# A change to a kernel

A Trainium2 kernel in raw Bass. Each change is traced through the code before it is run; then its result is given, and at the end why.

## The inputs

From the reference program:

~~~python
kernel_name = 'mk_seq_postln_d1_jaxref_r4_f234b4'
~~~

The reference program's inputs, by name, type and shape:

~~~text
L0_attn_x: float32 [16, 1024, 256]
L0_attn_W_in: float32 [1024, 256]
L0_attn_b_in: float32 [1024]
L0_attn_W_conv: float32 [512, 1, 4]
L0_attn_b_conv: float32 [512]
L0_attn_W_x: float32 [544, 512]
L0_attn_b_x: float32 [544]
L0_attn_W_out: float32 [256, 512]
L0_attn_b_out: float32 [256]
L0_attn_A_log: float32 [512, 16]
L0_attn_D: float32 [512]
L0_ffn_cn_w1: float32 [256, 256]
L0_ffn_cn_b1: float32 [256]
L0_ffn_cn_w2: float32 [256, 128]
L0_ffn_cn_b2: float32 [128]
L0_ffn_cn_w3: float32 [128, 64]
L0_ffn_cn_b3: float32 [64]
L0_ffn_cn_w4: float32 [64, 1]
L0_ffn_cn_b4: float32 [1]
L0_ffn_gc_w1: float32 [256, 128]
L0_ffn_gc_b1: float32 [128]
L0_ffn_gc_w2: float32 [128, 64]
L0_ffn_gc_b2: float32 [64]
L0_ffn_gc_w3: float32 [64, 1]
L0_ffn_gc_b3: float32 [1]
L0_ffn_adaptive_range: float32 [1]
~~~

## The kernel

This version passes the check below. Parts that the changes do not touch are left out, as marked.

~~~python
from contextlib import ExitStack
import concourse.bass as bass
from concourse import mybir
ALU = mybir.AluOpType
ACT = mybir.ActivationFunctionType
F32 = mybir.dt.float32
P = 128
BATCH, SEQ, DM = 16, 1024, 256
DI, NS, TAPS = 512, 16, 4
L = 512
DC = DI // P
EPS = 1e-5
LN_EXP = "natural_log_exp_and_others"
GELU_TANH = "gelu_and_others"
SILU = "silu_and_others"
CLAMP = 16.0
QUAD = 4
GROUP = P // QUAD
QT = SEQ // QUAD
PHASE = NS // QUAD
PERIOD = DC * QUAD * PHASE
UNITS = BATCH * PERIOD
FIRST, END = -PERIOD, UNITS + 76
WORK = 7
COPIES = 3
POOL_AT = (0, 5, 6, 8, 9, 12, 16, 17, 23, 25, 28, 34, 41, 42, 46, 48, 53, 56, 57, 60, 61, 62)
POOL_LAG = 2
REDUCE_LAG = 3
W_COLS = {}
# ... lines 30 to 34 left out
W_TOTAL = _at
V_COLS = {}
# ... lines 37 to 42 left out
V_TOTAL = _at
X_AT = (0, 0, 19, 25, 38, 39, 45, 47)
V_AT = (2, 5, 28, 28, 42, 41, 51, 51)
RES_AT = (0, 1, 27, 27, 39, 39, 48, 49)
BC_AT = 53
DELTA_AT = (7, 7, 2, 7)
O_AT = (4, 10, 11, 12)
T_AT = (15, 15, 16, 17)
CYCLES = 3
F_PER = 9
CYCLE_AT = (16, 30, 44)
F_AT = (0, 1, 2, 3, 4, 4, 6, 7, 7)
G_AT = (17, 19, 22)
E_AT = (57, 58, 58, 59)
X_TAKE = 3
RES_TAKE = 3
BC_TAKE = 3
DELTA_TAKE, DELTA_MAX, U_LAG = 3, 3, 6
O_STATS, O_RS, O_NORM = 3, 5, 4
T_TAKE = 2
GELU1_AT, GELU2_AT, GELU3_AT, GELU4_AT, TANH_AT = 3, 5, 7, 9, 9
MULT_AT, UPD_AT = 9, 12
DST_AT, UST_AT = (10, 7, 8, 10), (12, 7, 3, 12)
DLD_AT, ULD_AT = (12, 13, 16, 21), (12, 12, 17, 22)
SLD, YST = -2, 2
YGLD_AT = (3, 6, 9, 10)
RESST_AT = (11, 37, 48, 52)
X1ST_AT = (13, 17)
RELOAD_AT, XRES_AT = 56, 60
OUT_AT = (68, 67)
XFEAT_AT = 48
BCST_AT = 53
LB_AT, LC_AT = (57, 58, 61, 60), (62, 63, 63, 63)
SILU_AT = (9, 32, 45, 55)
def by_pool(u):
    return u % PERIOD in POOL_AT
_dve, _pool = [0], [0]
for _u in range(UNITS):
    _dve.append(_dve[-1] + (not by_pool(_u)))
    _pool.append(_pool[-1] + by_pool(_u))
def dve_products(u):
    return _dve[u + 1]
def pool_products(u):
    return _pool[u + 1]
def reduced_at(t):
    first, last = t - t % PHASE, t - t % PHASE + PHASE - 1
    return [u for u in range(first, t + 1) if t == (min(u + REDUCE_LAG, last) if by_pool(u) else u)]
REDUCED = {}
# ... lines 91 to 93 left out
def phase_reduced(g):
    return max(REDUCED[u] for u in range(PHASE * g, PHASE * g + PHASE))
def cycle_position(c, i):
    return CYCLE_AT[c] + F_AT[i]
def batch_at(t, position):
    f, rest = divmod(t - position, PERIOD)
    return f if rest == 0 and 0 <= f < BATCH else None
def block_at(t, table):
    for ahead in range(3):
        m = t // (4 * PHASE) + 1 - ahead
        if 0 <= m < BATCH * DC and t == 4 * PHASE * (m - 1) + table[(m - 1) % DC]:
            return m
    return None
def side_tasks(t):
    period, q = t // PERIOD, t % PERIOD
    tasks = []
    for f, pos in ((period - 2, q + PERIOD), (period - 1, q)):
        if 0 <= f < BATCH:
            tasks += [("o", f, n) for n in range(4) if O_AT[n] == pos]
            tasks += [("t", f, n) for n in range(4) if T_AT[n] == pos]
            tasks += [("f", f, F_PER * c + n) for c in range(CYCLES) for n in range(F_PER)
                      if cycle_position(c, n) == pos]
            tasks += [("g", f, n) for n in range(3) if G_AT[n] == pos]
            tasks += [("e", f, n) for n in range(4) if E_AT[n] == pos]
    block = t // (4 * PHASE) + 1
    if 0 <= block < BATCH * DC:
        for half in range(2):
            if t % (4 * PHASE) == DELTA_AT[(block - 1) % 4] + half:
                tasks.append(("d", block // DC, 2 * (block % DC) + half))
    nb = period + 1
    if nb < BATCH:
        tasks += [("x", nb, n) for n in range(8) if X_AT[n] == q]
        tasks += [("v", nb, n) for n in range(8) if V_AT[n] == q]
        tasks += [("r", nb, n) for n in range(8) if RES_AT[n] == q]
        if q == BC_AT:
            tasks.append(("c", nb, 0))
    return tasks
BANKS = 3
HOLD = {"x": 2, "v": 3, "r": 2, "d": 3, "c": 2, "o": 3, "t": 2, "g": 2, "e": 3}
HOLD_F = (3, 2, 3, 2, 3, 2, 2, 3, 3)
def assign_banks():
    until, had = [FIRST] * BANKS, [None] * BANKS
    bank_of, before = {}, {}
    for t in range(FIRST, END):
        for task in side_tasks(t):
            kind, _, n = task
            k = until.index(min(until))
            bank_of[task], before[task] = k, had[k]
            until[k] = max(until[k], t) + (HOLD_F[n % F_PER] if kind == "f" else HOLD[kind])
            had[k] = task
    return bank_of, before
BANK_OF, BEFORE = assign_banks()
def build(nc, x, xT, weights, vectors, out):
    x1_dram = nc.dram_tensor("x1_scratch", [BATCH, SEQ, DM], F32, kind="Internal").ap()
    bc_dram = nc.dram_tensor("bc_scratch", [2 * NS, SEQ], F32, kind="Internal").ap()
    res_dram = nc.dram_tensor("res_scratch", [2, DC, QUAD, QUAD, GROUP, QT], F32, kind="Internal").ap()
    y_dram = nc.dram_tensor("y_scratch", [2, DC, QUAD, QUAD, GROUP, QT], F32, kind="Internal").ap()
    d_dram = nc.dram_tensor("delta_scratch", [2, P, SEQ], F32, kind="Internal").ap()
    u_dram = nc.dram_tensor("u_scratch", [2, P, SEQ], F32, kind="Internal").ap()
    with ExitStack() as ctx:
        def sb(name, shape):
            return ctx.enter_context(nc.sbuf_tensor(name, shape, F32))
        def psum(name, shape):
            return ctx.enter_context(nc.psum_tensor(name, shape, F32))
        def sem(name):
            return ctx.enter_context(nc.semaphore(name))
# ... lines 160 to 162 left out
        xi = sb("xi", [P, 2, DC, SEQ])
        s_std = sb("s_std", [P, SEQ])
# ... lines 165 to 171 left out
        work = sb("work", [P, WORK, SEQ])
        yg = sb("yg", [P, 2, DC, QT])
        oT = sb("oT", [P, 2, SEQ])
        big = sb("big", [P, 2, SEQ])
# ... lines 176 to 190 left out
        def w(name, k, n, rows=slice(0, P)):
            a, _ = W_COLS[name]
            return w_all[rows, a:a + k * n].rearrange("p (k n) -> p k n", k=k)
        def v(name, c=0, rows=P):
            a, _ = V_COLS[name]
            return v_all[0:rows, a + c:a + c + 1]
        def vs(name):
            a, e = V_COLS[name]
            return v_all[:, a:e]
        w_in, w_x, w_out = w("in", 2, 2 * DI), w("x", 4, DI + 2 * NS), w("out", 4, DM)
        w1, w2, w3 = w("w1", 2, 256), w("w2", 2, 128), w("w3", 1, 64)
        w4 = (w("w4", 1, P, slice(0, 64)), w("w4", 1, P, slice(64, P)))
        g1, g2, g3 = w("g1", 2, 128), w("g2", 1, 64), w("g3", 1, P, slice(0, 64))
        eye, fold, b_out = vs("eye"), vs("fold"), vs("b_out")
        x1 = big[:, :, :].rearrange("p m t -> p (m t)").rearrange("p (k c) -> p k c", c=DM)
        x_res = oT[:, :, :].rearrange("p m t -> p (m t)").rearrange("p (k c) -> p k c", c=DM)
        mid, h3 = big[:, 0, :], big[:, 1, 0:L]
        u, bc_rows = soft, soft[:, 0:QT]
        da = psum("da", [P, 2, SEQ])
        y_sum = psum("y_sum", [P, L])
        banks = psum("banks", [P, BANKS, L])
        w_in_sem = sem("in_weights_loaded")
        w_rest_sem = sem("other_weights_loaded")
        v_in_sem = sem("vectors_loaded")
        xf_in = sem("x_feat_loaded")
        xr_in = sem("x_res_loaded")
        dq_in = [sem(f"delta_copied{i}") for i in range(COPIES)]
        uq_in = [sem(f"u_copied{i}") for i in range(COPIES)]
        b_in_ = [sem(f"b_loaded{i}") for i in range(PHASE)]
        c_in_ = [sem(f"c_loaded{i}") for i in range(PHASE)]
        bc_stored = sem("bc_stored")
        res_stored = sem("res_stored")
        d_stored, u_stored = sem("delta_stored"), sem("u_stored")
        sq_in = [sem(f"s_quad_loaded{i}") for i in range(2)]
        y_stored = [sem(f"y_stored{i}") for i in range(2)]
        yg_in = [sem(f"yg_loaded{i}") for i in range(2)]
        x1_stored = [sem(f"x1_stored{i}") for i in range(2)]
        re_in = sem("residual_loaded")
        out_done = [sem(f"out_stored{i}") for i in range(2)]
        act_setup = sem("act_setup")
        pool_setup = sem("pool_setup")
        x_ready, x_taken, conv_ready, xi_ready = sem("x_ready"), sem("x_taken"), sem("conv_ready"), sem("xi_ready")
        r_ready, r_taken, res_ready = sem("r_ready"), sem("r_taken"), sem("res_ready")
        d_ready, soft_step, soft_done = sem("d_ready"), sem("soft_step"), sem("soft_done")
        delta_ready, u_ready = sem("delta_ready"), sem("u_ready")
        c_ready, c_taken = sem("bc_ready"), sem("bc_taken")
        da_ready, dbx_ready, scanned = sem("da_ready"), sem("dbx_ready"), sem("scanned")
        prod_dve, prod_pool = sem("products_by_vector"), sem("products_by_gpsimd")
        reduced, gated = sem("units_reduced"), sem("gated")
        o_ready, o_stat, o_mv, o_log, o_rstd, o_norm = (
            sem("o_" + n) for n in ("ready", "stat", "mv", "log", "rstd", "norm"))
# ... lines 242 to 248 left out
        def couplings(t):
            period, q = t // PERIOD, t % PERIOD
            return [(f, pos) for f, pos in ((period - 2, q + PERIOD), (period - 1, q)) if 0 <= f < BATCH]
        def prepared(t):
            nb = t // PERIOD + 1
            return (nb, t % PERIOD) if nb < BATCH else (None, None)
        def delta_at(t, lag):
            for half in range(2):
                s = t - lag - half
                m = s // (4 * PHASE) + 1
                if 0 <= m < BATCH * DC and s % (4 * PHASE) == DELTA_AT[(m - 1) % 4]:
                    return m, half
            return None, None
        @block.sync
        def _(sp):
            def load_x_feat(b):
                sp.dma_start(x_feat[:, :, :], xT[b].rearrange("(k p) t -> p k t", p=P)).then_inc(xf_in, 16)
            def store_delta(m):
                sp.wait_ge(delta_ready, 2 * m + 2)
                if m >= 2:
                    for g in range(QUAD * (m - 2), QUAD * (m - 1)):
                        sp.wait_ge(dq_in[g % COPIES], 16 * (g // COPIES + 1))
                sp.dma_start(d_dram[m % 2], delta[:, :]).then_inc(d_stored, 16)
            def store_u(m):
                sp.wait_ge(u_ready, m + 1)
                if m >= 2:
                    for g in range(QUAD * (m - 2), QUAD * (m - 1)):
                        sp.wait_ge(uq_in[g % COPIES], 16 * (g // COPIES + 1))
                sp.dma_start(u_dram[m % 2], u[:, :]).then_inc(u_stored, 16)
            def load_delta(g):
                c, slot, m = g % QUAD, g % COPIES, g // QUAD
                sp.wait_ge(d_stored, 16 * (m + 1))
                if g >= COPIES:
                    sp.wait_ge(da_ready, PHASE * (g - COPIES) + PHASE)
                sp.dma_start(delta_q[:, slot, :], d_dram[m % 2, GROUP * c:GROUP * c + GROUP, :].unsqueeze(1)
                             .broadcast_to([GROUP, QUAD, SEQ])).then_inc(dq_in[slot], 16)
            def load_u(g):
                c, slot, m = g % QUAD, g % COPIES, g // QUAD
                sp.wait_ge(u_stored, 16 * (m + 1))
                if g >= COPIES:
                    sp.wait_ge(dbx_ready, PHASE * (g - COPIES) + PHASE)
                sp.dma_start(u_q[:, slot, :], u_dram[m % 2, GROUP * c:GROUP * c + GROUP, :].unsqueeze(1)
                             .broadcast_to([GROUP, QUAD, SEQ])).then_inc(uq_in[slot], 16)
            def load_s_quad(pair):
                b, m, c, slot = pair // 8, (pair // 2) % DC, 2 * (pair % 2), pair % 2
                if pair >= 2:
                    sp.wait_ge(y_stored[slot], 16 * (pair // 2))
                sp.wait_ge(res_stored, 64 * (DC * b + m + 1))
                sp.dma_start(s_quad[:, slot, :, :], res_dram[b % 2, m, c:c + 2].rearrange("c k p t -> (k p) c t")) \
                  .then_inc(sq_in[slot], 16)
            def store_y(pair):
                b, m, c, slot = pair // 8, (pair // 2) % DC, 2 * (pair % 2), pair % 2
                sp.wait_ge(gated, pair + 1)
                if b >= 2 and pair % 8 == 0:
                    for i in range(2):
                        sp.wait_ge(yg_in[i], 128 * (b - 1))
                sp.dma_start(y_dram[b % 2, m, c:c + 2].rearrange("c k p t -> (k p) c t"), s_quad[:, slot, :, :]) \
                  .then_inc(y_stored[slot], 16)
            def load_yg(f, n):
                i = 4 * f + n
                for slot in range(2):
                    sp.wait_ge(y_stored[slot], 16 * 4 * (f + 1))
                if i >= 2:
                    sp.wait_ge(o_ready, i - 1)
                for c in range(QUAD):
                    sp.dma_start(yg[GROUP * c:GROUP * c + GROUP, n % 2, :, :],
                                 y_dram[f % 2, :, c, n].rearrange("m p t -> p m t")).then_inc(yg_in[n % 2], 16)
            def load_rows(j, tile, first, signal):
                sp.dma_start(tile[:, j, :], bc_dram[first + QUAD * j:first + QUAD * j + QUAD, :].unsqueeze(0)
                             .broadcast_to([GROUP, QUAD, SEQ])).then_inc(signal[j], 16)
            def load_b(nb, j):
                sp.wait_ge(bc_stored, 64 * (nb + 1))
                if nb:
                    sp.wait_ge(dbx_ready, PERIOD * nb - PHASE + j + 1)
                load_rows(j, b_quad, 0, b_in_)
            def load_c(nb, j):
                sp.wait_ge(bc_stored, 64 * (nb + 1))
                if nb:
                    end = PERIOD * nb - PHASE + j
                    if by_pool(end):
                        sp.wait_ge(prod_pool, pool_products(end))
                    else:
                        sp.wait_ge(prod_dve, dve_products(end))
                load_rows(j, c_quad, NS, c_in_)
            sp.dma_start(v_all[:, :], vectors).then_inc(v_in_sem, 16)
            load_x_feat(0)
            first = W_COLS["x"][0]
            sp.dma_start(w_all[:, 0:first], weights[:, 0:first]).then_inc(w_in_sem, 16)
            sp.dma_start(w_all[:, first:], weights[:, first:]).then_inc(w_rest_sem, 16)
            for t in range(FIRST, END):
                ahead = t + PERIOD
# ... lines 340 to 362 left out
                        sp.wait_ge(x1_stored[h], 16 * (f + 1))
                    sp.wait_ge(updated, CYCLES * f + CYCLES)
                    sp.dma_start(x1, x1_dram[f].rearrange("(k p) c -> p k c", p=P)).then_inc(re_in, 16)
                for h in range(2):
                    if (f := batch_at(t - PERIOD, OUT_AT[h])) is not None:
                        sp.wait_ge(e_norm, 4 * f + 2 * h + 2)
                        sp.dma_start(out[f, h * L:(h + 1) * L, :].rearrange("(k p) c -> p k c", p=P),
                                     x1[:, 4 * h:4 * h + 4, :]).then_inc(out_done[h], 16)
                if (f := batch_at(t, XRES_AT)) is not None:
                    if f:
                        sp.wait_ge(e_ready, 4 * f)
                    sp.dma_start(x_res, x[f].rearrange("(k p) c -> p k c", p=P)).then_inc(xr_in, 16)
                for n in range(DC):
                    if (nb := batch_at(ahead, RESST_AT[n])) is not None:
                        sp.wait_ge(res_ready, DC * nb + n + 1)
                        for c in range(QUAD):
                            sp.dma_start(res_dram[nb % 2, n, c].rearrange("k p t -> p k t"),
                                         s_std[GROUP * c:GROUP * c + GROUP, :].rearrange("p (k t) -> p k t", k=QUAD)) \
                              .then_inc(res_stored, 16)
                if (nb := batch_at(ahead, XFEAT_AT)) is not None and nb + 1 < BATCH:
                    sp.wait_ge(r_ready, 8 * nb + 8)
                    load_x_feat(nb + 1)
                if (nb := batch_at(ahead, BCST_AT)) is not None:
                    for j in range(PHASE):
                        if nb:
                            sp.wait_ge(c_in_[j], 16 * nb)
                            sp.wait_ge(b_in_[j], 16 * nb)
                    sp.wait_ge(c_taken, nb + 1)
                    for k in range(QUAD):
                        sp.dma_start(bc_dram[:, QT * k:QT * k + QT], bc_rows[GROUP * k:GROUP * k + GROUP, :]) \
                          .then_inc(bc_stored, 16)
                for j in range(PHASE):
                    if (nb := batch_at(ahead, LB_AT[j])) is not None:
                        load_b(nb, j)
                    if (nb := batch_at(ahead, LC_AT[j])) is not None:
                        load_c(nb, j)
            for h in range(2):
                sp.wait_ge(out_done[h], BATCH * 16)
                sp.wait_ge(x1_stored[h], BATCH * 16)
            sp.wait_ge(bc_stored, BATCH * 64)
            sp.wait_ge(res_stored, BATCH * DC * 64)
        @block.tensor
        def _(pe):
            def await_bank(task):
                kind, f, n = task
                if kind == "x":
                    pe.wait_ge(x_taken, 8 * f + n + 1)
                elif kind == "v":
                    pe.wait_ge(xi_ready, 8 * f + n + 1)
                elif kind == "r":
                    pe.wait_ge(r_taken, 8 * f + n + 1)
                elif kind == "d":
                    pe.wait_ge(delta_ready, 2 * DC * f + n + 1)
                elif kind == "c":
                    pe.wait_ge(c_taken, f + 1)
                elif kind == "o":
                    pe.wait_ge(o_norm, 4 * f + n + 1)
                elif kind == "t":
                    pe.wait_ge(t_taken, 4 * f + n + 1)
                elif kind == "g":
                    pe.wait_ge(g_taken, 3 * f + n + 1)
                elif kind == "e":
                    pe.wait_ge(e_norm, 4 * f + n + 1)
                elif n % F_PER < 7:
                    pe.wait_ge(f_taken, 7 * (CYCLES * f + n // F_PER) + n % F_PER + 1)
                else:
                    pe.wait_ge(f_prod, 2 * (CYCLES * f + n // F_PER) + n % F_PER - 6)
            def prepare(kind, nb, n, bank):
# ... lines 431 to 438 left out
                elif kind == "v":
                    m, half = n // 2, 1 - n % 2
                    pe.wait_ge(x_taken, 8 * nb + 2 * m + 2)
                    for k in (3, 2, 1, 0):
                        s = TAPS - 1 - k
                        to = s if half == 0 else 0
                        mm = pe.matmul(banks[:, bank, to:], taps[:, m, k, :],
                                       xi[:, nb % 2, m, half * L + to - s:half * L + L - s], start=k == 3, stop=k == 0)
                    mm.then_inc(conv_ready, 1)
                elif kind == "r":
                    m, half = n // 2, n % 2
                    for k in range(2):
                        mm = pe.matmul(banks[:, bank, :], w_in[:, k, DI + m * P:DI + m * P + P],
                                       x_feat[:, k, half * L:half * L + L], start=k == 0, stop=k == 1)
                    mm.then_inc(r_ready, 1)
                elif kind == "d":
                    m, half = n // 2, n % 2
                    pe.wait_ge(xi_ready, 8 * nb + 8)
                    for k in range(4):
                        mm = pe.matmul(banks[:, bank, :], w_x[:, k, m * P:m * P + P],
                                       xi[:, nb % 2, k, half * L:half * L + L], start=k == 0, stop=k == 3)
                    mm.then_inc(d_ready, 1)
                else:
                    pe.wait_ge(xi_ready, 8 * nb + 8)
                    for k in range(4):
                        for i in range(QUAD):
# ... lines 465 to 467 left out
            def couple(kind, f, n, bank):
# ... lines 469 to 512 left out
                else:
# ... lines 514 to 530 left out
                    elif i == 6:
                        pe.wait_ge(f_taken, 7 * cycle + 6)
                        for half in range(2):
                            mm = pe.matmul(shared[64 * half:64 * half + 64, :], w3[:, 0, :],
                                           mid[:, half * L:half * L + L], start=True, stop=True)
                    else:
                        half = i - 7
                        pe.wait_ge(f_taken, 7 * cycle + 7)
                        mm = pe.matmul(shared, w4[half][:, 0, :], h3[64 * half:64 * half + 64, :],
                                       start=True, stop=True)
                    mm.then_inc(f_ready, 1)
            pe.wait_ge(v_in_sem, 16)
            pe.wait_ge(w_in_sem, 16)
            pe.wait_ge(pool_setup, 2)
            rest = False
            for t in range(FIRST, END):
                if 0 <= t < UNITS:
                    g, r = t // PHASE, t % PHASE
                    b, m, c = g // 16, (g // QUAD) % DC, g % QUAD
                    cols = slice(QT * (g % 2), QT * (g % 2) + QT)
                    if r == 0:
                        if g % 2 == 0 and g:
                            pe.wait_ge(gated, g // 2)
                        for i in range(QUAD):
                            pe.matmul(y_sum[GROUP * i:GROUP * i + GROUP, cols], diag_d[:, m, GROUP * c:GROUP * c + GROUP],
                                      xi[:, b % 2, m, QT * i:QT * i + QT], start=True, stop=False)
                    for un in reduced_at(t):
                        if by_pool(un):
                            pe.wait_ge(prod_pool, pool_products(un))
                        else:
                            pe.wait_ge(prod_dve, dve_products(un))
                        done = REDUCED[un] == phase_reduced(g)
                        for i in range(QUAD):
                            mm = pe.matmul(y_sum[GROUP * i:GROUP * i + GROUP, cols], fold,
                                           work[:, un % WORK, QT * i:QT * i + QT], start=False, stop=done)
                        mm.then_inc(reduced, 1)
                for task in side_tasks(t):
                    kind, f, n = task
                    if kind in "cd" and not rest:
                        pe.wait_ge(w_rest_sem, 16)
                        rest = True
                    if BEFORE[task] is not None:
                        await_bank(BEFORE[task])
                    if kind in "xvrdc":
                        prepare(kind, f, n, BANK_OF[task])
                    else:
                        couple(kind, f, n, BANK_OF[task])
        @block.scalar
        def _(act):
            loaded = {"set": None}
            def table(name):
                if loaded["set"] != name:
                    nc.scalar.preload_act_table_set(name)
                    loaded["set"] = name
            def deviations(mv, log, rstd, n, i):
                act.wait_ge(mv, n + 1)
                table(LN_EXP)
                act.activation(log_var[:, i, :], mean_var[:, i, :, 1], ACT.Ln, bias=eps_col[:, 0:1], scale=1.0) \
                   .then_inc(log, 1)
                act.wait_ge(log, n + 1)
                act.activation(r_std[:, i, :], log_var[:, i, :], ACT.Exp, scale=-0.5).then_inc(rstd, 1)
            def take_f(f, c, i):
                cycle = CYCLES * f + c
                shared = banks[:, BANK_OF["f", f, F_PER * c + i], :]
                act.wait_ge(f_ready, F_PER * cycle + i + 1)
                if i < 4:
                    half, m = i // 2, i % 2
                    dst, bias = big[:, m, half * L:half * L + L], v("b1", m)
                elif i < 6:
                    dst, bias = mid[:, (i - 4) * L:(i - 4) * L + L], v("b2")
                else:
                    dst, bias = h3, v("b3")
                act.activation(dst, shared, ACT.Gelu, bias=bias, scale=1.0).then_inc(f_taken, 1)
            def take_g(f, n):
                rows = 64 if n == 1 else P
                act.wait_ge(g_ready, 3 * f + n + 1)
                if n < 2:
                    act.activation(g_act[0:rows, n:n + 1], banks[0:rows, BANK_OF["g", f, n], 0:1], ACT.Gelu,
                                   bias=v(("gb1", "gb2")[n], 0, rows), scale=1.0 / SEQ if n == 0 else 1.0) \
                       .then_inc(g_taken, 1)
                else:
                    act.activation(g_act[:, 2:3], banks[:, BANK_OF["g", f, 2], 0:1], ACT.Tanh,
                                   bias=coef_g[:, 0:1], scale=0.5).then_inc(g_taken, 1)
            act.wait_ge(v_in_sem, 16)
            table(LN_EXP)
            act.activation(neg_a[:, :], vs("A"), ACT.Exp).then_inc(act_setup, 1)
            act.wait_ge(pool_setup, 2)
            for t in range(FIRST, END):
                if 0 <= t < UNITS:
                    g, slot = t // PHASE, (t // PHASE) % COPIES
                    if t % PHASE == 0:
                        act.wait_ge(dq_in[slot], 16 * (g // COPIES + 1))
                    if t >= 2:
                        if by_pool(t - 2):
                            act.wait_ge(scanned, t - 1)
                        else:
                            act.wait_ge(prod_dve, dve_products(t - 2))
                    table(LN_EXP)
                    act.activation(da[:, t % 2, :], delta_q[:, slot, :], ACT.Exp,
                                   scale=neg_a[:, t % PERIOD:t % PERIOD + 1]).then_inc(da_ready, 1)
                for f, pos in couplings(t):
                    for n in range(4):
# ... lines 633 to 642 left out
                    for c in range(CYCLES):
# ... lines 644 to 664 left out
                        if at == GELU4_AT:
                            table(GELU_TANH)
                            take_f(f, c, 6)
                            if c == 0:
                                take_g(f, 2)
                                act.wait_ge(g_taken, 3 * f + 3)
                                act.activation(coef[:, 3:4], g_act[:, 2:3], ACT.Identity, bias=coef[:, 2:3],
                                               scale=coef[:, 1:2]).then_inc(alpha_ready, 1)
                                act.wait_ge(alpha_ready, f + 1)
                        if at == TANH_AT:
# ... lines 675 to 680 left out
                                   .then_inc(f_tanh, 1)
                            for half in range(2):
                                shared = banks[:, BANK_OF["f", f, F_PER * c + 7 + half], :]
                                act.wait_ge(f_tanh, 2 * cycle + half + 1)
                                act.activation(shared, shared, ACT.Identity, bias=coef[:, 3:4], scale=coef[:, 0:1]) \
                                   .then_inc(cs_ready, 1)
                nb, pos = prepared(t)
                if nb is not None:
                    for n in range(8):
                        if pos == X_AT[n] + X_TAKE:
                            m, half = n // 2, n % 2
                            act.wait_ge(x_ready, 8 * nb + n + 1)
                            act.activation(xi[:, nb % 2, m, half * L:half * L + L], banks[:, BANK_OF["x", nb, n], :],
                                           ACT.Identity, bias=v("b_in", m), scale=1.0).then_inc(x_taken, 1)
                    for n in range(8):
                        if pos == RES_AT[n] + RES_TAKE:
                            act.wait_ge(r_ready, 8 * nb + n + 1)
                            if (count := DC * nb + n // 2) > 0:
                                act.wait_ge(res_stored, 64 * count)
                            act.activation(s_std[:, (n % 2) * L:(n % 2) * L + L], banks[:, BANK_OF["r", nb, n], :],
                                           ACT.Identity, bias=v("b_in", DC + n // 2), scale=1.0).then_inc(r_taken, 1)
                    for m in range(DC):
                        if pos == SILU_AT[m]:
                            table(SILU)
                            act.wait_ge(conv_ready, 8 * nb + 2 * m + 2)
                            for n in (2 * m, 2 * m + 1):
                                half = 1 - n % 2
                                act.activation(xi[:, nb % 2, m, half * L:half * L + L], banks[:, BANK_OF["v", nb, n], :],
                                               ACT.Silu, bias=v("b_conv", m), scale=1.0).then_inc(xi_ready, 1)
                            act.wait_ge(r_taken, 8 * nb + 2 * m + 2)
                            act.activation(s_std[:, :], s_std[:, :], ACT.Silu).then_inc(res_ready, 1)
                    if pos == BC_AT + BC_TAKE:
                        act.wait_ge(c_ready, nb + 1)
                        if nb:
                            act.wait_ge(u_stored, 16 * DC * nb)
                        act.activation(bc_rows[:, :], banks[:, BANK_OF["c", nb, 0], 0:QT], ACT.Identity,
                                       bias=v("b_bc"), scale=1.0).then_inc(c_taken, 1)
                m, half = delta_at(t, DELTA_TAKE)
                if m is not None:
                    cols = slice(half * L, half * L + L)
                    n = 2 * m + half
                    act.wait_ge(d_ready, n + 1)
                    if m and half == 0:
                        act.wait_ge(u_stored, 16 * m)
                    if m % DC == 0:
                        act.wait_ge(bc_stored, 64 * (m // DC + 1))
                    table(LN_EXP)
                    act.activation(soft[:, cols], banks[:, BANK_OF["d", m // DC, 2 * (m % DC) + half], :], ACT.Relu,
                                   bias=soft_bias[:, m % DC:m % DC + 1], scale=-1.0).then_inc(soft_step, 1)
                    act.wait_ge(soft_step, 2 * n + 1)
                    act.activation(soft[:, cols], soft[:, cols], ACT.Exp, bias=clamp_col[:, 0:1], scale=-1.0) \
                       .then_inc(soft_step, 1)
                    act.wait_ge(soft_step, 2 * n + 2)
                    act.activation(soft[:, cols], soft[:, cols], ACT.Ln, bias=1.0, scale=1.0).then_inc(soft_done, 1)
                if 0 <= t < UNITS - 1:
                    table(LN_EXP)
        @block.vector
        def _(dve):
            def moments(ready, st, mv, n, i, bank):
                dve.wait_ge(ready, n + 1)
                for r in range(2):
                    ins = dve.bn_stats(stats[:, i, r, :], banks[:, bank, r * DM:(r + 1) * DM])
                ins.then_inc(st, 1)
                dve.wait_ge(st, n + 1)
                for r in range(2):
                    ins = dve.bn_aggr(mean_var[:, i, r, :], stats[:, i, r, :])
                ins.then_inc(mv, 1)
            def normalise(rstd, norm, n, i, bank, dst):
                dve.wait_ge(rstd, n + 1)
                for r in range(2):
                    ins = dve.tensor_scalar(dst[:, r, :], banks[:, bank, r * DM:(r + 1) * DM], mean_var[:, i, r, 0:1],
                                            r_std[:, i, r:r + 1], ALU.subtract, ALU.mult)
                ins.then_inc(norm, 1)
            def gate(pair):
                slot = pair % 2
                dve.wait_ge(reduced, phase_reduced(2 * pair + 1))
                dve.wait_ge(sq_in[slot], 16 * (pair // 2 + 1))
                dve.tensor_tensor(s_quad[:, slot, :, :], y_sum[:, :].rearrange("p (i t) -> p i t", i=2),
                                  s_quad[:, slot, :, :], ALU.mult).then_inc(gated, 1)
            dve.wait_ge(pool_setup, 2)
            for t in range(FIRST, END):
                g, j, slot = t // PHASE, t % PHASE, t % WORK
                main = 0 <= t < UNITS
                if main:
                    dve.wait_ge(da_ready, t + 1)
                    dve.wait_ge(dbx_ready, t + 1)
                    dst = work[:, slot, :] if by_pool(t) else da[:, t % 2, :]
                    dve.tensor_tensor_scan(dst, da[:, t % 2, :], work[:, slot, :], 0.0, ALU.mult, ALU.add) \
                       .then_inc(scanned, 1)
                if t % (2 * PHASE) == 0 and 2 <= g <= 16 * BATCH:
                    gate(g // 2 - 1)
                if main and not by_pool(t):
                    if t % PERIOD < 2 * PHASE:
                        dve.wait_ge(c_in_[j], 16 * (t // PERIOD + 1))
                    dve.wait_ge(scanned, t + 1)
                    dve.tensor_tensor(work[:, slot, :], da[:, t % 2, :], c_quad[:, j, :], ALU.mult).then_inc(prod_dve, 1)
                for f, pos in couplings(t):
                    for n in range(4):
                        if pos == O_AT[n] + O_STATS:
                            moments(o_ready, o_stat, o_mv, 4 * f + n, n, BANK_OF["o", f, n])
                        if pos == O_AT[n] + O_NORM:
                            if n == 0 and f:
                                for h in range(2):
                                    dve.wait_ge(out_done[h], 16 * f)
                            normalise(o_rstd, o_norm, 4 * f + n, n, BANK_OF["o", f, n], x1[:, 2 * n:2 * n + 2, :])
                        if pos == E_AT[n] + O_STATS:
# ... lines 787 to 789 left out
                    for c in range(CYCLES):
                        if pos == CYCLE_AT[c] + MULT_AT:
                            cycle = CYCLES * f + c
                            for half in range(2):
                                cols = slice(half * L, half * L + L)
                                shared = banks[:, BANK_OF["f", f, F_PER * c + 7 + half], :]
                                dve.wait_ge(cs_ready, 2 * cycle + half + 1)
                                if half == 0:
                                    dve.wait_ge(f_ready, F_PER * cycle + 9)
                                dve.tensor_tensor(big[:, :, cols], shared.unsqueeze(1).broadcast_to([P, 2, L]),
                                                  oT[:, :, cols], ALU.mult).then_inc(f_prod, 1)
                m, half = delta_at(t, DELTA_MAX)
                if m is not None:
                    cols = slice(half * L, half * L + L)
                    dve.wait_ge(soft_done, 2 * m + half + 1)
                    if m and half == 0:
                        dve.wait_ge(d_stored, 16 * m)
                    dve.scalar_tensor_tensor(out=delta[:, cols],
                                             in0=banks[:, BANK_OF["d", m // DC, 2 * (m % DC) + half], :],
                                             scalar=v("b_x", m % DC), in1=soft[:, cols],
                                             op0=ALU.add, op1=ALU.max).then_inc(delta_ready, 1)
        @block.gpsimd
        def _(pool):
            pool.memset(eps_col[:, :], EPS)
            pool.memset(clamp_col[:, :], CLAMP)
            pool.wait_ge(v_in_sem, 16)
            for m in range(DC):
                for k in range(TAPS):
                    pool.tensor_scalar(taps[:, m, k, :], eye, v("w_conv", m * TAPS + k), 0.0, ALU.mult, ALU.add)
            for m in range(DC):
                pool.tensor_scalar(diag_d[:, m, :], eye, v("D", m), 0.0, ALU.mult, ALU.add)
            pool.tensor_scalar(soft_bias[:, :], vs("b_x"), -1.0, CLAMP, ALU.mult, ALU.add)
            pool.tensor_tensor(coef[:, 3:4], v("range"), v("sign"), ALU.mult)
            pool.tensor_scalar(coef[:, 2:3], v("sign"), 0.1, 0.0, ALU.mult, ALU.add)
            pool.tensor_scalar(half_b4[:, 0:1], v("b4"), 0.5, 0.0, ALU.mult, ALU.add)
            pool.tensor_scalar(coef_g[:, 0:1], v("gb3"), 0.5, 0.0, ALU.mult, ALU.add).then_inc(pool_setup, 1)
            pool.wait_ge(pool_setup, 1)
            pool.tensor_scalar(coef[:, 0:1], coef[:, 3:4], 0.3, 0.0, ALU.mult, ALU.add)
            pool.tensor_scalar(coef[:, 1:2], coef[:, 3:4], 0.7, 0.0, ALU.mult, ALU.add)
            pool.wait_ge(act_setup, 1)
            pool.tensor_scalar(neg_a[:, :], neg_a[:, :], -1.0, 0.0, ALU.mult, ALU.add).then_inc(pool_setup, 1)
            for t in range(FIRST, END):
                if 0 <= t < UNITS:
                    g, j, slot = t // PHASE, t % PHASE, t % WORK
                    copied = g % COPIES
                    if j == 0:
                        pool.wait_ge(uq_in[copied], 16 * (g // COPIES + 1))
                    if t % PERIOD < PHASE:
                        pool.wait_ge(b_in_[j], 16 * (t // PERIOD + 1))
                    if t >= WORK:
                        pool.wait_ge(reduced, REDUCED[t - WORK])
                    pool.tensor_tensor(work[:, slot, :], u_q[:, copied, :], b_quad[:, j, :], ALU.mult) \
                        .then_inc(dbx_ready, 1)
                un = t - POOL_LAG
                if 0 <= un < UNITS and by_pool(un):
                    if un % PERIOD < 2 * PHASE:
                        pool.wait_ge(c_in_[un % PHASE], 16 * (un // PERIOD + 1))
                    pool.wait_ge(scanned, un + 1)
                    pool.tensor_tensor(work[:, un % WORK, :], work[:, un % WORK, :], c_quad[:, un % PHASE, :], ALU.mult) \
                        .then_inc(prod_pool, 1)
                for f, pos in couplings(t):
                    for c in range(CYCLES):
                        if pos == CYCLE_AT[c] + UPD_AT:
                            cycle = CYCLES * f + c
                            pool.wait_ge(f_prod, 2 * cycle + 2)
                            pool.tensor_tensor(oT[:, 0, :], oT[:, 0, :], big[:, 1, :], ALU.add)
                            pool.tensor_tensor(oT[:, 1, :], oT[:, 1, :], big[:, 0, :], ALU.subtract).then_inc(updated, 1)
                m, half = delta_at(t, U_LAG)
                if m is not None and half == 0:
                    pool.wait_ge(delta_ready, 2 * m + 2)
                    pool.wait_ge(xi_ready, 8 * (m // DC) + 2 * (m % DC) + 2)
                    pool.tensor_tensor(u[:, :], delta[:, :], xi[:, (m // DC) % 2, m % DC, :], ALU.mult).then_inc(u_ready, 1)
def kernel(**inputs):
    import numpy as np
# ... lines 864 to 868 left out
    def stacked(m):
        k, n = m.shape
        if k < P:
            return np.concatenate([m, np.zeros((P - k, n), np.float32)], 0)
        return m.reshape(k // P, P, n).transpose(1, 0, 2).reshape(P, -1)
    def column(vec):
        return stacked(vec.reshape(-1, 1))
    def everywhere(vec):
        return np.broadcast_to(vec.reshape(1, -1), (P, vec.size))
    def again(m, times):
        return np.concatenate([m] * times, 0)
# ... lines 880 to 893 left out
        np.repeat(np.eye(GROUP, dtype=np.float32), QUAD, 0), everywhere(a("b_out")),
# ... lines 895 to 899 left out
    args = [nc.dram_tensor(n, arr.shape, mybir.dt.from_np(arr.dtype), kind="ExternalInput").ap()
            for n, arr in arrays.items()]
    out = nc.dram_tensor("out_0", [BATCH, SEQ, DM], F32, kind="ExternalOutput").ap()
# ... lines 903 to 906 left out
~~~

## The check

Each version is built for the chip and then run in the instruction-level simulator with its race detector on. The run must end, and the outputs must be finite and agree with the reference within bounds. A version can fail by a data race, a semaphore race, a deadlock, NaN or inf, wrong values, a read of memory that it has not written, or a refusal by the build. The simulator fills memory that was never written with NaN and refuses most reads of bytes that still belong to an earlier tile. The race detector takes semaphore waits and drains, with what follows from them, as order. Queue order serves between TensorE's matmuls and transposes, except in the row-tile case below; on another engine it does not order a compute instruction's write after an earlier compute instruction's read, whatever the distance. It also counts as data races, when nothing orders them, two engines on one PSUM bank and 32-partition quadrant, reads included; two matmuls from different row tiles of one tiling mode into one bank and quadrant; and two Pool instructions in which different Q7 cores both read or both write the same 16 partitions, the cores being counted from each operand's start partition. A wait on an engine's compute instruction covers its earlier compute instructions. Most reads of SBUF or PSUM bytes last written under another tensor's name are refused, padding included.

## Change 1, to the kernel above

~~~diff
--- before.py
+++ after.py
@@ -74,6 +74,12 @@
 BCST_AT = 53
 LB_AT, LC_AT = (57, 58, 61, 60), (62, 63, 63, 63)
 SILU_AT = (9, 32, 45, 55)
+BY_VECTOR = DC - 1
+X_FIRST, V_FIRST, RES_FIRST = (0, 0, 1, 1, 2, 2, 3, 3), (-1, -1, -1, -1, -1, -1, 7, 7), (57, 57, 58, 58, 59, 59, 60, 60)
+SILU_FIRST, RES_TAKE_FIRST = (8, 9, 10, 11), 3
+XFEAT_FIRST, RESST_FIRST = 63, (64, 65, 66, 67)
+def first_or(nb, first, other):
+    return other if nb else first
 def by_pool(u):
     return u % PERIOD in POOL_AT
 _dve, _pool = [0], [0]
@@ -122,9 +128,9 @@
                 tasks.append(("d", block // DC, 2 * (block % DC) + half))
     nb = period + 1
     if nb < BATCH:
-        tasks += [("x", nb, n) for n in range(8) if X_AT[n] == q]
-        tasks += [("v", nb, n) for n in range(8) if V_AT[n] == q]
-        tasks += [("r", nb, n) for n in range(8) if RES_AT[n] == q]
+        tasks += [("x", nb, n) for n in range(8) if first_or(nb, X_FIRST, X_AT)[n] == q]
+        tasks += [("v", nb, n) for n in range(8) if first_or(nb, V_FIRST, V_AT)[n] == q]
+        tasks += [("r", nb, n) for n in range(8) if first_or(nb, RES_FIRST, RES_AT)[n] == q]
         if q == BC_AT:
             tasks.append(("c", nb, 0))
     return tasks
@@ -206,6 +212,7 @@
         x_res = oT[:, :, :].rearrange("p m t -> p (m t)").rearrange("p (k c) -> p k c", c=DM)
         mid, h3 = big[:, 0, :], big[:, 1, 0:L]
         u, bc_rows = soft, soft[:, 0:QT]
+        first_gates = (s_std[:, :], big[:, 0, :], big[:, 1, :], oT[:, 1, :])
         da = psum("da", [P, 2, SEQ])
         y_sum = psum("y_sum", [P, L])
         banks = psum("banks", [P, BANKS, L])
@@ -229,6 +236,7 @@
         out_done = [sem(f"out_stored{i}") for i in range(2)]
         act_setup = sem("act_setup")
         pool_setup = sem("pool_setup")
+        conv_step = sem("first_conv_step")
         x_ready, x_taken, conv_ready, xi_ready = sem("x_ready"), sem("x_taken"), sem("conv_ready"), sem("xi_ready")
         r_ready, r_taken, res_ready = sem("r_ready"), sem("r_taken"), sem("res_ready")
         d_ready, soft_step, soft_done = sem("d_ready"), sem("soft_step"), sem("soft_done")
@@ -289,6 +297,11 @@
                     sp.wait_ge(dbx_ready, PHASE * (g - COPIES) + PHASE)
                 sp.dma_start(u_q[:, slot, :], u_dram[m % 2, GROUP * c:GROUP * c + GROUP, :].unsqueeze(1)
                              .broadcast_to([GROUP, QUAD, SEQ])).then_inc(uq_in[slot], 16)
+            def store_gates(nb, n, gates):
+                for c in range(QUAD):
+                    sp.dma_start(res_dram[nb % 2, n, c].rearrange("k p t -> p k t"),
+                                 gates[GROUP * c:GROUP * c + GROUP, :].rearrange("p (k t) -> p k t", k=QUAD)) \
+                      .then_inc(res_stored, 16)
             def load_s_quad(pair):
                 b, m, c, slot = pair // 8, (pair // 2) % DC, 2 * (pair % 2), pair % 2
                 if pair >= 2:
@@ -369,17 +382,20 @@
                         sp.dma_start(out[f, h * L:(h + 1) * L, :].rearrange("(k p) c -> p k c", p=P),
                                      x1[:, 4 * h:4 * h + 4, :]).then_inc(out_done[h], 16)
                 if (f := batch_at(t, XRES_AT)) is not None:
+                    if f == 0:
+                        sp.wait_ge(res_stored, 64 * DC)
                     if f:
                         sp.wait_ge(e_ready, 4 * f)
                     sp.dma_start(x_res, x[f].rearrange("(k p) c -> p k c", p=P)).then_inc(xr_in, 16)
                 for n in range(DC):
-                    if (nb := batch_at(ahead, RESST_AT[n])) is not None:
-                        sp.wait_ge(res_ready, DC * nb + n + 1)
-                        for c in range(QUAD):
-                            sp.dma_start(res_dram[nb % 2, n, c].rearrange("k p t -> p k t"),
-                                         s_std[GROUP * c:GROUP * c + GROUP, :].rearrange("p (k t) -> p k t", k=QUAD)) \
-                              .then_inc(res_stored, 16)
-                if (nb := batch_at(ahead, XFEAT_AT)) is not None and nb + 1 < BATCH:
+                    if ahead == RESST_FIRST[n]:
+                        sp.wait_ge(r_taken, 2 * n + 2)
+                        store_gates(0, n, first_gates[n])
+                    if (nb := batch_at(ahead, RESST_AT[n])) is not None and nb:
+                        sp.wait_ge(res_ready, DC * (nb - 1) + n + 1)
+                        store_gates(nb, n, s_std)
+                nb = 0 if ahead == XFEAT_FIRST else batch_at(ahead, XFEAT_AT)
+                if nb is not None and nb + 1 < BATCH and (nb or ahead == XFEAT_FIRST):
                     sp.wait_ge(r_ready, 8 * nb + 8)
                     load_x_feat(nb + 1)
                 if (nb := batch_at(ahead, BCST_AT)) is not None:
@@ -539,10 +555,8 @@
                         mm = pe.matmul(shared, w4[half][:, 0, :], h3[64 * half:64 * half + 64, :],
                                        start=True, stop=True)
                     mm.then_inc(f_ready, 1)
-            pe.wait_ge(v_in_sem, 16)
             pe.wait_ge(w_in_sem, 16)
-            pe.wait_ge(pool_setup, 2)
-            rest = False
+            rest = made = False
             for t in range(FIRST, END):
                 if 0 <= t < UNITS:
                     g, r = t // PHASE, t % PHASE
@@ -566,6 +580,9 @@
                         mm.then_inc(reduced, 1)
                 for task in side_tasks(t):
                     kind, f, n = task
+                    if kind == "v" and not made:
+                        pe.wait_ge(pool_setup, 2)
+                        made = True
                     if kind in "cd" and not rest:
                         pe.wait_ge(w_rest_sem, 16)
                         rest = True
@@ -614,7 +631,7 @@
             act.wait_ge(v_in_sem, 16)
             table(LN_EXP)
             act.activation(neg_a[:, :], vs("A"), ACT.Exp).then_inc(act_setup, 1)
-            act.wait_ge(pool_setup, 2)
+            made = False
             for t in range(FIRST, END):
                 if 0 <= t < UNITS:
                     g, slot = t // PHASE, (t // PHASE) % COPIES
@@ -687,28 +704,39 @@
                 nb, pos = prepared(t)
                 if nb is not None:
                     for n in range(8):
-                        if pos == X_AT[n] + X_TAKE:
+                        if pos == first_or(nb, X_FIRST, X_AT)[n] + X_TAKE:
                             m, half = n // 2, n % 2
                             act.wait_ge(x_ready, 8 * nb + n + 1)
                             act.activation(xi[:, nb % 2, m, half * L:half * L + L], banks[:, BANK_OF["x", nb, n], :],
                                            ACT.Identity, bias=v("b_in", m), scale=1.0).then_inc(x_taken, 1)
                     for n in range(8):
-                        if pos == RES_AT[n] + RES_TAKE:
+                        if nb and pos == RES_AT[n] + RES_TAKE:
                             act.wait_ge(r_ready, 8 * nb + n + 1)
-                            if (count := DC * nb + n // 2) > 0:
-                                act.wait_ge(res_stored, 64 * count)
+                            act.wait_ge(res_stored, 64 * (DC * nb + n // 2))
                             act.activation(s_std[:, (n % 2) * L:(n % 2) * L + L], banks[:, BANK_OF["r", nb, n], :],
                                            ACT.Identity, bias=v("b_in", DC + n // 2), scale=1.0).then_inc(r_taken, 1)
+                        if nb == 0 and pos == RES_FIRST[n] + RES_TAKE_FIRST:
+                            table(SILU)
+                            act.wait_ge(r_ready, n + 1)
+                            act.activation(first_gates[n // 2][:, (n % 2) * L:(n % 2) * L + L],
+                                           banks[:, BANK_OF["r", 0, n], :], ACT.Silu, bias=v("b_in", DC + n // 2),
+                                           scale=1.0).then_inc(r_taken, 1)
                     for m in range(DC):
-                        if pos == SILU_AT[m]:
+                        if pos == first_or(nb, SILU_FIRST, SILU_AT)[m]:
                             table(SILU)
-                            act.wait_ge(conv_ready, 8 * nb + 2 * m + 2)
+                            if nb == 0 and m < BY_VECTOR:
+                                act.wait_ge(conv_step, TAPS * m + TAPS)
+                                act.activation(xi[:, 0, m, :], work[:, m, :], ACT.Silu, bias=v("b_conv", m), scale=1.0) \
+                                   .then_inc(xi_ready, 2)
+                                continue
+                            act.wait_ge(conv_ready, 8 * nb + 2 * m + 2 - 2 * BY_VECTOR)
                             for n in (2 * m, 2 * m + 1):
                                 half = 1 - n % 2
                                 act.activation(xi[:, nb % 2, m, half * L:half * L + L], banks[:, BANK_OF["v", nb, n], :],
                                                ACT.Silu, bias=v("b_conv", m), scale=1.0).then_inc(xi_ready, 1)
-                            act.wait_ge(r_taken, 8 * nb + 2 * m + 2)
-                            act.activation(s_std[:, :], s_std[:, :], ACT.Silu).then_inc(res_ready, 1)
+                            if nb:
+                                act.wait_ge(r_taken, 8 * nb + 2 * m + 2)
+                                act.activation(s_std[:, :], s_std[:, :], ACT.Silu).then_inc(res_ready, 1)
                     if pos == BC_AT + BC_TAKE:
                         act.wait_ge(c_ready, nb + 1)
                         if nb:
@@ -717,6 +745,9 @@
                                        bias=v("b_bc"), scale=1.0).then_inc(c_taken, 1)
                 m, half = delta_at(t, DELTA_TAKE)
                 if m is not None:
+                    if not made:
+                        act.wait_ge(pool_setup, 2)
+                        made = True
                     cols = slice(half * L, half * L + L)
                     n = 2 * m + half
                     act.wait_ge(d_ready, n + 1)
@@ -757,7 +788,16 @@
                 dve.wait_ge(sq_in[slot], 16 * (pair // 2 + 1))
                 dve.tensor_tensor(s_quad[:, slot, :, :], y_sum[:, :].rearrange("p (i t) -> p i t", i=2),
                                   s_quad[:, slot, :, :], ALU.mult).then_inc(gated, 1)
-            dve.wait_ge(pool_setup, 2)
+            dve.wait_ge(v_in_sem, 16)
+            for m in range(BY_VECTOR):
+                dve.wait_ge(x_taken, 2 * m + 2)
+                dve.tensor_scalar(work[:, m, :], xi[:, 0, m, :], v("w_conv", m * TAPS + TAPS - 1), 0.0,
+                                  ALU.mult, ALU.add).then_inc(conv_step, 1)
+                for back in range(1, TAPS):
+                    dve.wait_ge(conv_step, TAPS * m + back)
+                    dve.scalar_tensor_tensor(out=work[:, m, back:], in0=xi[:, 0, m, 0:SEQ - back],
+                                             scalar=v("w_conv", m * TAPS + TAPS - 1 - back), in1=work[:, m, back:],
+                                             op0=ALU.mult, op1=ALU.add).then_inc(conv_step, 1)
             for t in range(FIRST, END):
                 g, j, slot = t // PHASE, t % PHASE, t % WORK
                 main = 0 <= t < UNITS
~~~

### Trace

**Step 1. Hunks.**
- Constants: `BY_VECTOR = 3`, tables for batch 0, `first_or`.
- `side_tasks`: batch 0 uses `X_FIRST`, `V_FIRST`, `RES_FIRST`; this alters `BANK_OF` and `BEFORE`.
- `first_gates`: `s_std`, both halves of `big`, and `oT[:, 1]`.
- New semaphore `conv_step`.
- `store_gates`: four DMAs into `res_dram`, 64 on `res_stored`.
- Sync: wait before `x_res`; batch 0 gates stored at ahead 64 to 67; `x_feat` for batch 1 at ahead 63; `res_ready` count shifted by one batch.
- PE: setup waits removed, `pool_setup` moved to the first "v".
- Act: `pool_setup` wait moved to the first delta; batch 0 takes and gates changed; `conv_ready` count lowered by 6.
- Vector: `pool_setup` wait replaced by `v_in_sem`; a convolution of m = 0..2 through `work[:, m]`.

**Step 2. Who uses setup data early?** PE "x" and "r" tasks read `w_in` and `x_feat`; `w_in_sem` is kept. The `xf_in` wait would be in the left-out part of `prepare`. `taps` is first read in a "v", behind `pool_setup` 2. `diag_d` and `fold` are read from t=0, later on PE, and Pool itself waited for `v_in_sem`. Of the setup data, Act before its new wait reads only `vs("A")` and `v(...)` biases, after `v_in_sem`. `soft_bias`, `clamp_col` and `neg_a` come after. The first delta take has s=-9, so t=-6, before t=0, so `made` is set in time. Vector's printed operands are from `v_all` or made by waited engines.

**Step 3. Vector convolution.** m=0: wait `x_taken` 2, then `tensor_scalar` brings `conv_step` to 1. back=1 waits 1, back=2 waits 2, back=3 waits 3; final value 4. m=2 ends at 12. Act waits `TAPS * m + TAPS` = 4, 8, 12. Weight index `m*TAPS + 3 - back` with shift `back` equals the former s = 3-k. The read ranges are 0:1024-back and back:1024, of equal length. Both SBUF tensors start in quadrant 0, so the two-input quadrant hazard does not arise. Act overwrites `xi[:, 0, m]` only after `conv_step` says its readers finished.

**Step 4. Is `work` free when the main loop starts?** Pool writes `work[:, 0]` at t=0 and `work[:, 1]` at t=1. Act's reads end in `xi_ready`. PE waits `xi_ready` 8 before "d", which leads to `d_ready`, `soft_done`, `delta_ready` 2, and Pool waits for that before computing u. Ordered for all three slots.

**Step 5. `xi_ready` and `conv_ready`.** Batch 0 gives 2+2+2 then 1+1 = 8. `await_bank` on ("v",0,6) wants 7, which is given by the first m=3 half. `conv_ready` is 2 after batch 0; Act waits 8-6=2. Batch 1, m=0: 8+2-6=4, and two more increments give 4. All consistent.

**Step 6. Can batch 0 preparation deadlock?** "x" tasks at q 0..3 are taken at q 3..6, in n order. "v" 6 and 7 run at q=7, and SiLUs at 8..11. "c" runs at 53 and is taken at 56; "d" at 55 and 56 is taken at 58 and 59. "r" runs at 57..60 and is taken at 60..63. The last take is at t=-1, still inside batch 0's window. PE may wait for a bank until Act reaches q=62, and Act needs only earlier PE work. Sync at ahead 63 waits `r_ready` 8, supplied at q=60. No cycle in printed lines.

**Step 7. Gate buffers.** Sync waits `r_taken` 2, 4, 6, 8, all incremented by Act in order. Batch 1's first gate copy overwrites `s_std` after `res_stored` 64*4 = 256, the full total. `x_res` overwrites `oT` only after 256. `big` is next written by coupling of batch 0, after gates that need `sq_in`, hence `res_stored` up to 256. These reuse points close.

**Step 8. Does `res_stored` still identify each store?** Formerly, batch 0's later gate copies into `s_std` had `act.wait_ge(res_stored, 64 * count)`. With one shared `s_std`, store n could not be issued until stores 0..n-1 had landed. That wait is removed for batch 0. Now sync runs `sp.wait_ge(r_taken, 2 * n + 2)` and `store_gates(0, n, first_gates[n])` for n=0..3 at t=0,1,2,3. All `r_taken` values were reached by t=-1 on Act. So 16 DMAs, worth 256, can be in flight on one semaphore.

**Step 9. The partial wait.** `load_s_quad(pair)` does `sp.wait_ge(res_stored, 64 * (DC * b + m + 1))`. For pair 0 that is 64. Its call stands in left-out lines; pair 0 is gated at t=8 and `SLD = -2` suggests t=6, after all four stores. Value 64 can come from store 0's four DMAs, or from any mixture of the sixteen. The Trainium skill's DMA page says that completion is not FIFO per issuing engine, that each transfer's engines add separately, and that two in-flight DMAs on one semaphore can satisfy a wait before the first landed.

**Step 10. Does another wait close it?** Act waits for 256 at position 3 of batch 1, but after that iteration's `da` at t=3. Sync's `load_delta(3)` waits `da_ready` 4, which is exactly that earlier `da`. `load_u(3)` waits `dbx_ready` 4 from Pool, which tells nothing about stores. The first `gated` needs `sq_in`, so it follows the load. No printed line puts the full 256 before sync's wait for 64. The read of `res_dram[0, 0, 0:2]` is then also unordered with store 0's write.

**Step 11. Correction for the unseen call site.** Were `load_s_quad(0)` placed before t=0, sync would wait on its own later store. The tables read more naturally as two units before the gate, so that hang is less likely. Later batches keep Act's serialising waits and are sound.

**Step 12. Weighing.** The convolution, counts and buffer reuse hold. The fault is the lost one-store-at-a-time discipline on `res_stored`: a wait for 64 (batch 0, m=0) that different increments can meet, met before the dependent DRAM read runs. The forecast is a semaphore race, with a DRAM data race as its consequence and a hang as the remote alternative.

Verdict before the run: it fails with a semaphore race (chance of passing: 14 in 100).

### Result

The version failed with a semaphore race.

~~~text
SemaphoreRace: SP (I-106) waits for semaphore $120 res_stored >= 64, which can be met by SP (I-94) (incremented it to 16), SP (I-95) (incremented it to 32), SP (I-96) (incremented it to 48), SP (I-97) (incremented it to 64) and also by SP (I-101) (incremented it to 80), SP (I-102) (incremented it to 96), SP (I-103) (incremented it to 112), SP (I-104) (incremented it to 128): on hardware the wait may pass after either.
~~~

## Trying a fix

Steps 8 and 9 found this: I-106 waits for `res_stored` 64, meant from I-94 to I-97, but I-101 to I-104 are already in flight. Each batch 0 store must be issued only after the earlier stores have landed; waiting there works wherever the left-out load call stands.

~~~diff
--- before.py
+++ after.py
@@ -391,4 +391,6 @@
                     if ahead == RESST_FIRST[n]:
                         sp.wait_ge(r_taken, 2 * n + 2)
+                        if n:
+                            sp.wait_ge(res_stored, 64 * n)
                         store_gates(0, n, first_gates[n])
                     if (nb := batch_at(ahead, RESST_AT[n])) is not None and nb:
~~~

Stores 1 to 3 now wait for 64, 128 and 192, the full totals of what sync issued before, so every later increment is ordered after the counted ones. Sync waits only on its own earlier DMAs, so no cycle arises. Batch 1's increments already follow Act's wait for 256. What remains is a fault that the first race hid, in bank reuse or in a left-out load placed before its store. Chance of passing: 85 in 100.

The patched version passed the check.

The pass bears out the cause; the patched version was not run on a chip. The added wait cures the fault but over-orders: the stores of batch 0 no longer overlap, though their sources and targets are disjoint. So "must be issued only after the earlier stores have landed" is too strong: one semaphore per store would do. "Wherever the left-out load call stands" is also too wide: a load before its own store would hang.

## Why change 1 failed

The deciding rule is in the message and in the Trainium skill's DMA page: in-flight DMAs sharing a semaphore can satisfy a wait before the first has landed. Before the change, Act waited for `64 * count` before refilling the one `s_std`, and SP's `res_ready` wait followed. The change drops that wait for batch 0, so a chip could load `s_quad` from gates not yet written. That harm was not run.

The trace in hindsight. Steps 8 and 9 decided it, and the mechanism is right, but the extent is not what the message shows. Step 9 placed the load at "t=6, after all four stores"; this rested on left-out lines and `SLD`. The message lists only the eight increments of stores 0 and 1 and puts the wait shortly after them, so it likely came before store 2. In that case the "any mixture of the sixteen" of step 9 is too wide, since only the eight DMAs of stores 0 and 1 can meet the wait. Stores 2 and 3 are issued only after the wait has passed. Step 11's "two units before the gate" repeats step 9's guess. Step 10's search around t=3 is then unnecessary, though its numbers (256, `da_ready` 4) recount correctly. The result settles step 11: the wait follows store 0, so the imagined hang on SP's own later store does not occur. The patched version retains the convolution and the reuse of `big` and `oT`, and passed the check.

To carry over. When a change gives DMA stores separate source buffers, list the buffer-reuse waits that disappear. If these kept one store in flight on a shared counting semaphore, check every partial-count wait on it.
